# A change to a kernel

A Trainium2 kernel in raw Bass. Each change is traced through the code before it is run; then its result is given, and at the end why.

## The inputs

From the reference program:

~~~python
kernel_name = 'mk_perceiver_d2_seqx_r8_4ee678'
~~~

The reference program's inputs, by name, type and shape:

~~~text
x: float32 [2, 128, 128]
ctx_1024: float32 [2, 2048, 128]
L0_xattn_Wq: float32 [128, 128]
L0_xattn_bq: float32 [128]
L0_xattn_Wk: float32 [128, 128]
L0_xattn_bk: float32 [128]
L0_xattn_Wv: float32 [128, 128]
L0_xattn_bv: float32 [128]
L0_xattn_Wo: float32 [128, 128]
L0_xattn_bo: float32 [128]
L0_attn_Wq: float32 [128, 128]
L0_attn_Wk: float32 [128, 128]
L0_attn_Wv: float32 [128, 128]
L0_attn_Wb: float32 [16, 128]
L0_attn_bb: float32 [16]
L0_attn_Wo: float32 [128, 128]
L0_attn_bo: float32 [128]
L0_attn_scale: float32 [128]
L0_ffn_signatures_raw: float32 [64, 128]
L0_ffn_knot_values: float32 [8]
L0_ffn_temperature: float32 [1]
L0_ffn_compress_w1: float32 [128, 32]
L0_ffn_compress_b1: float32 [32]
L0_ffn_compress_w2: float32 [32, 2]
L0_ffn_compress_b2: float32 [2]
L0_ffn_spline_w1: float32 [64, 2, 16]
L0_ffn_spline_b1: float32 [64, 16]
L0_ffn_spline_w2: float32 [64, 16, 1]
L0_ffn_spline_b2: float32 [64, 1]
L0_ffn_directions: float32 [64, 128]
L0_ffn_norm_gamma: float32 [128]
L0_ffn_norm_beta: float32 [128]
L0_ffn_output_scale: float32 [1]
L1_xattn_Wq: float32 [128, 128]
L1_xattn_Wkv: float32 [128, 256]
L1_attn_Wq: float32 [1024, 128]
L1_attn_Wk: float32 [1024, 128]
L1_attn_Wv: float32 [1024, 128]
L1_attn_Wa: float32 [1024, 128]
L1_attn_ba: float32 [1024]
L1_attn_Wb: float32 [16, 128]
L1_attn_bb: float32 [16]
L1_attn_Wg: float32 [1024, 128]
L1_attn_Wo: float32 [128, 1024]
L1_attn_qcw: float32 [1024, 1, 4]
L1_attn_qcb: float32 [1024]
L1_attn_kcw: float32 [1024, 1, 4]
L1_attn_kcb: float32 [1024]
L1_attn_vcw: float32 [1024, 1, 4]
L1_attn_vcb: float32 [1024]
L1_attn_ln_w: float32 [64]
L1_attn_ln_b: float32 [64]
L1_ffn_Wg: float32 [128, 8]
L1_ffn_We: float32 [8, 128, 128]
L1_ffn_be: float32 [8, 128]
~~~

## The kernel

This version passes the check below. Parts that the changes do not touch are left out, as marked.

~~~python
from contextlib import ExitStack
import concourse.bass as bass
from concourse import mybir
ALU = mybir.AluOpType
ACT = mybir.ActivationFunctionType
F32 = mybir.dt.float32
BF16 = mybir.dt.bfloat16
I32 = mybir.dt.int32
AX_X = mybir.AxisListType.X
ARENA2 = 15680
P = 128
B = 2
# ... lines 13 to 25 left out
C, C_N = columns(("ident", P), ("causal", P), ("head_of", H), ("cos", 8), ("sin", 8), ("first8", 8),
# ... lines 27 to 33 left out
WA1S, WA1S_N = columns(("b", P), ("qcw", 32), ("qcb", 8), ("kcw", 32), ("kcb", 8), ("vcw", 32), ("vcb", 8),
                       ("lnw", 8), ("lnb", 8), ("ba", 8), ("bb", 1))
WF1, WF1_N = columns(("g", 8), ("e", 1024), ("be", P))
def perceiver_kernel(nc, ins, out):
    with ExitStack() as ctx:
# ... lines 39 to 43 left out
        ident = cst[:, C["ident"]]
        X = sb("X", [P, B, P])
# ... lines 46 to 48 left out
        early = sb("early", [P, WX0_N + WA0_N + WF0_N + WX1_N])
# ... lines 50 to 53 left out
        wa1s = sb("wa1s", [P, WA1S_N])
        wf1 = sb("wf1", [P, WF1_N])
        small = sb("small", [P, 256])
        work = sb("work", [P, 1024])
        banks = ctx.enter_context(nc.psum_tensor("banks", [P, 8, 512], F32))
# ... lines 59 to 74 left out
        Qf = sb("Qf", [P, 3, B * P])
# ... lines 76 to 95 left out
        decay = take(2 * P).rearrange("p (n t) -> p n t", n=2)
# ... lines 97 to 116 left out
        par = take(B * 193).rearrange("p (b n) -> p b n", b=B)
# ... lines 118 to 127 left out
        s.update({n: sem(n) for n in ("in_ctx", "x1_wqk", "x1_wqk_in", "x1_q", "x1_q_in", "x1_scores", "x1_max",
                                      "x1_probs", "x1_turned", "x1_turned_act", "x1_turned_dve", "x1_u", "x1_u_in",
# ... lines 130 to 136 stand in the diff
        kq = ctxT[:, :].rearrange("p (blk c b n t) -> p blk c b n t", blk=8, c=NC, b=B, n=2)
        kN = arena[0:64, 0:1024]
# ... lines 139 to 141 left out
        GQ = arena[:, 8192:12288].rearrange("p (b c r s) -> p b c r s", b=B, c=NC, r=CH)
# ... lines 143 to 146 left out
        a1 = take(2048).rearrange("p (b t i) -> p b t i", b=B, t=P)
        pre = take(2 * NC * 17 * 8).rearrange("p (b c r i) -> p b c r i", b=B, c=NC, r=17)
# ... lines 149 to 162 stand in the diff
        P1 = Qf[:, 0, :].rearrange("p (b s i) -> p b s i", b=B, i=8)
        T1 = [Qf[:, 1 + n, :].rearrange("p (b r i) -> p b r i", b=B, r=CH) for n in range(2)]
        DUt = work[:, 0:1024]
        Ap = early[:, 2304:2496].bitcast(BF16).rearrange("p (i part n) -> p part n i", i=8, part=3)
        Ares = Qf[:, 0, 0:128].rearrange("p (n i) -> p n i", i=8)
        AEt = early[0:48, 1280:1792].bitcast(BF16)
        Gp = arena[:, 12288:15360].bitcast(BF16).rearrange("p (x nt part h) -> p x nt part h", x=4, nt=32, part=3)
        Gres = arena[:, 15360:16384].rearrange("p (m c nt h) -> p m c nt h", m=2, c=2, h=8)
        Gh = arena2[0:48, GH0:GH0 + 4096].bitcast(BF16).rearrange("p (g n) -> p g n", g=16)
# ... lines 172 to 178 stand in the diff
        place = [(u, k) for u, unit in enumerate(units) for k in range(len(unit))]
        convs = [n for n, (name, i) in enumerate(plan) if name in "kqv"]
# ... lines 181 to 186 left out
        gsig = D1all[:, 3072:3584].rearrange("p (n t) -> p n t", n=2)
        gatew = arena[:, 2048:4096].rearrange("p (b t i) -> p b t i", b=B, t=P)
        gateb = D1all[:, 3584:4096].rearrange("p (n t) -> p n t", n=2)
# ... lines 190 to 200 stand in the diff
        moe = small[:, 144:160].rearrange("p (b e) -> p b e", b=B)
        rest = small[:, 160:176].rearrange("p (b e) -> p b e", b=B)
# ... lines 203 to 208 left out
        class Count:
            def __init__(self, eng, name):
                self.eng, self.sem, self.n = eng, s[name], 0
            def link(self, ins):
                self.mark(ins)
                self.settle()
            def mark(self, ins):
                self.n += 1
                ins.then_inc(self.sem, 1)
            def settle(self):
                self.eng.wait_ge(self.sem, self.n)
# ... lines 220 to 275 left out
        def _(pool):
# ... lines 277 to 298 left out
            pool.tensor_tensor(sig[:, 0:8], up[:, 0:8], up[:, 8:16], ALU.subtract).then_inc(s["f0_sig"], 1)
            pool.wait_ge(s["f0_sig"], 1)
            plink(pool.tensor_tensor(dknot[:, 0:7], wf0[:, WF0["knots"]][:, 1:8], wf0[:, WF0["knots"]][:, 0:7],
# ... lines 302 to 307 stand in the diff
                y = conv[m % 8].rearrange("p (b c t) -> p c b t", b=B, c=NC)
                sig_ = csig[:, m % 4, :].rearrange("p (b c t) -> p c b t", b=B, c=NC)
                if name == "v":
                    dst = vb[:, :, :, i8].rearrange("p b (c t) -> p c b t", c=NC)
# ... lines 312 to 404 stand in the diff
            pe.wait_ge(s["in_wx0"], 16)
# ... lines 406 to 604 left out
            def add_gateb(k):
                pe.wait_ge(s["a1_gateb"], k + 1)
                for b in range(B):
                    m = pe.matmul(banks[:, 6, P * b:P * (b + 1)], gateb[:, k % 2, P * b:P * (b + 1)],
                                  wgo[:, 1024 + P * k:1024 + P * (k + 1)], start=(k == 0 and b == 0),
                                  stop=(k == 7 and b == 1))
                m.then_inc(s["a1_gateb_used"], 1)
            def gram(blk):
                pe.wait_ge(s["a1_silu"], 2 * blk + 2)
                for b in range(B):
                    for c4 in range(2):
                        for hp in range(2):
                            for m in range(4):
                                kqc = kq[64 * hp:64 * hp + 64, blk, 4 * c4 + m, b, :, :].rearrange("p n t -> p (n t)")
                                i = pe.matmul(banks[32 * m:32 * m + 32, 2 * b + hp,
                                                    32 * (8 * c4 + blk):32 * (8 * c4 + blk) + 32],
                                              kqc, kqc, start=True, stop=True)
                    if blk == 7:
                        i.then_inc(s["a1_gram"], 1)
            n = 0
            for u, unit in enumerate(units):
                if u >= 3:
                    done = sum(len(x) for x in units[:u - 2])
                    pe.wait_ge(s["a1_lin"], done)
                    if units[u - 3][0][0] in "kv":
                        pe.wait_ge(s["a1_conv"], sum(name in "kqv" for name, _ in plan[:done]))
                for name, i in unit:
                    w = wa1s[:, WA1S["b"]] if name == "b" else wgo[:, P * i:P * (i + 1)] if name == "g" else \
                        wa1[:, 1024 * "qkva".index(name) + P * i:1024 * "qkva".index(name) + P * (i + 1)]
# ... lines 634 to 647 stand in the diff
            placed = ("a1_gk", "a1_gq")
            def turn_gram(g):
                b, c4, half, n2 = g // 8, g // 4 % 2, g // 2 % 2, g % 2
                pe.wait_ge(s["a1_g2"], 2 * b + 2)
                pe.wait_ge(s["a1_g3"], 2 * b + 2)
# ... lines 653 to 658 left out
                i.then_inc(s["a1_gt"], 1)
            def spread_gram(g):
# ... lines 661 to 663 left out
                if g == 2:
                    pe.wait_ge(s["a1_g3"], 4)
# ... lines 666 to 671 left out
            for g in range(16):
                if g + 2 < 16:
                    turn_gram(g + 2)
# ... lines 675 to 682 stand in the diff
                        rows = slice(32 * b, 32 * b + 32)
                        for blk in range(8):
# ... lines 685 to 689 left out
                    i.then_inc(s["a1_ds"], 1)
                    for b in range(B):
                        for hp in range(2):
                            n = 8 * (NC * b + c)
                            i = pe.matmul(banks[64 * hp:64 * hp + 64, 2 + b, :],
# ... lines 695 to 708 stand in the diff
                            pair = [kq[64 * hp:64 * hp + 64, blk, c + n, b, :, :].rearrange("p n t -> p (n t)")
# ... lines 710 to 713 left out
                if c == 0:
                    pe.wait_ge(s["a1_pre"], 2)
# ... lines 716 to 720 left out
                if c >= 1:
                    pe.wait_ge(s["a1_s"], c)
# ... lines 723 to 730 left out
                pe.wait_ge(s["a1_xd"], c + 1)
                for i8 in range(8):
                    i = pe.transpose(banks[0:64, 2 + i8 // 4, P * (i8 % 4):P * (i8 % 4 + 1)],
# ... lines 734 to 740 stand in the diff
                    for hp in range(2):
                        for b in range(B):
                            q4 = 64 * hp + 32 * b
                            rows = slice(32 * b, 32 * b + 32)
                            i = pe.matmul(banks[q4:q4 + 32, 0, 64 * blk:64 * blk + 64], Gx[rows, 8 * hp + blk, :],
# ... lines 746 to 751 stand in the diff
                for i8 in range(8):
                    for hp in range(2):
                        half = slice(64 * hp, 64 * hp + 64)
                        i = pe.matmul(banks[half, 6, 64 * i8:64 * i8 + 64], SKn[half, i8:512:8], ident[half, half],
# ... lines 756 to 773 stand in the diff
            for b in range(B):
# ... lines 775 to 793 left out
        def _(act):
# ... lines 795 to 867 left out
            for n, (name, i) in enumerate(plan):
                act.wait_ge(s["a1_psum"], place_last[n] + 1)
                src = product(n)
                if name == "b":
                    act.activation(nb[:, :, :].rearrange("p b t -> p (b t)"), src, ACT.Sigmoid,
                                   bias=wa1s[:, WA1S["bb"]]).then_inc(s["a1_lin"], 1)
                elif name == "g":
                    if i >= 2:
# ... lines 876 to 889 stand in the diff
                        act.wait_ge(s["a1_silu"], m - 7)
                    act.activation(conv[m % 8], src, ACT.Identity, scale=wa1s[:, WA1S[name + "cw"]][:, 4 * i + 3:4 * i + 4],
                                   bias=wa1s[:, WA1S[name + "cb"]][:, i:i + 1]).then_inc(s["a1_lin"], 1)
# ... lines 893 to 897 left out
            for x in range(4):
                b, hp = divmod(x, 2)
                act.wait_ge(s["a1_gram"], b + 1)
                act.activation(Gp[:, 2 * b:2 * b + 2, :, 0, 8 * hp:8 * hp + 8],
                               banks[:, x, :].rearrange("p (c h nt) -> p c nt h", c=2, h=8), ACT.Copy
                               ).then_inc(s["a1_g1"], 1)
                act.wait_ge(s["a1_gres"], x + 1)
                act.activation(Gp[:, 2 * b:2 * b + 2, :, 1, 8 * hp:8 * hp + 8], Gres[:, x % 2], ACT.Copy
                               ).then_inc(s["a1_g2"], 1)
            def copy_gram(g):
                act.wait_ge(s["a1_gt"], g + 1)
                act.activation(Gh[:, g, :].rearrange("p (t m s) -> p t m s", t=8, m=4),
                               turned_gram(g), ACT.Copy).then_inc(s["a1_gt_act"], 1)
            act.wait_ge(s["a1_silu"], 24)
            copy_gram(1)
            for g in range(1, 16, 2):
                b, c4, half = g // 8, g // 4 % 2, g // 2 % 2
                if g + 2 < 16:
                    copy_gram(g + 2)
                act.wait_ge(s["a1_bc"], g + 1)
# ... lines 918 to 932 stand in the diff
                                   banks[:, :, :].bitcast(BF16)[0:48, 4, :].rearrange("p (i l) -> p i l", i=8), ACT.Copy
                                   ).then_inc(s["a1_ae_in"], 1)
# ... lines 935 to 944 stand in the diff
            act.wait_ge(s["f1_psum"], 3)
            act.activation(gatesT, banks[0:8, 5, 0:256], ACT.Copy).then_inc(s["f1_gatesT_in"], 1)
        @block.vector
        def _(dve):
            steps = Count(dve, "dve_steps")
            link = steps.link
            def inv_sqrt(v, y, t, u):
                link(dve.tensor_scalar(t.bitcast(I32), v.bitcast(I32), 1, None, ALU.logical_shift_right))
                link(dve.tensor_scalar(y.bitcast(I32), t.bitcast(I32), -1.0, float(0x5F3759DF), ALU.mult, ALU.add))
                for _ in range(3):
                    link(dve.tensor_tensor(t, y, v, ALU.mult))
                    link(dve.scalar_tensor_tensor(u, t, -0.5, y, ALU.mult, ALU.mult))
                    link(dve.scalar_tensor_tensor(y, u, 1.5, y, ALU.add, ALU.mult))
# ... lines 958 to 986 left out
                    i = dve.tensor_scalar(Qm[part][:, hh, :], P0, cst[:, C["half"]][:, hh:hh + 1], None, ALU.mult)
# ... lines 988 to 1119 left out
                i = dve.scalar_tensor_tensor(h2[:, b, :], hx[:, b, :], small[:, 44 + b:45 + b], wa0[:, WA0["scale"]],
                                             ALU.mult, ALU.mult)
# ... lines 1122 to 1211 left out
            for n, (name, i8) in enumerate(plan):
# ... lines 1213 to 1215 left out
                    dve.tensor_scalar(nbf, nbf, -1.0 / 64, None, ALU.mult).then_inc(s["a1_beta"], 1)
# ... lines 1217 to 1220 left out
                elif n in convs[1::2]:
                    dve.wait_ge(s["a1_lin"], n + 1)
# ... lines 1223 to 1232 left out
                            link(i)
            dve.wait_ge(s["a1_beta"], 1)
            dve.wait_ge(s["a1_gateb_used"], 8)
            dve.tensor_tensor(X[:, :, :], X[:, :, :], banks[:, 6, 0:256].rearrange("p (b d) -> p b d", b=B), ALU.add).then_inc(s["x_ready"], 1)
            dve.tensor_copy(lanes[:, :], cst[0:48, C["lanes"]])
            for x in range(4):
                dve.wait_ge(s["a1_g1"], x + 1)
                if x >= 2:
                    dve.wait_ge(s["a1_g2"], x - 1)
                b, hp = divmod(x, 2)
                part = [Gp[:, 2 * b:2 * b + 2, :, n, 8 * hp:8 * hp + 8] for n in range(3)]
                dve.tensor_tensor(Gres[:, x % 2], banks[:, x, :].rearrange("p (c h nt) -> p c nt h", c=2, h=8),
                                  part[0], ALU.subtract).then_inc(s["a1_gres"], 1)
                dve.wait_ge(s["a1_gres"], x + 1)
                dve.wait_ge(s["a1_g2"], x + 1)
                dve.tensor_tensor(part[2], Gres[:, x % 2], part[1], ALU.subtract).then_inc(s["a1_g3"], 1)
            def copy_gram(g):
                dve.wait_ge(s["a1_gt"], g + 1)
                dve.tensor_copy(Gh[:, g, :].rearrange("p (t m s) -> p t m s", t=8, m=4),
                                turned_gram(g)).then_inc(s["a1_gt_dve"], 1)
            dve.wait_ge(s["a1_silu"], 24)
            copy_gram(0)
            for g in range(0, 16, 2):
                b, c4, half = g // 8, g // 4 % 2, g // 2 % 2
# ... lines 1257 to 1260 left out
                dve.tensor_tensor(GK[:, b, 4 * c4:4 * c4 + 4, 8 * half:8 * half + 8, :].rearrange("p m t s -> p t m s"),
                                  banks[:, (6, 7, 2, 3)[g % 4], :].rearrange("p (t m s) -> p t m s", t=8, m=4),
                                  w.to_broadcast([P, 8, 4, CH]), ALU.mult).then_inc(s["a1_gk"], 1)
            dve.wait_ge(s["a1_gk"], 8)
            def weights_k(c, r):
                return dve.tensor_tensor(WK[:, :, r, 1:r + 1, :], D1[c % 3][:, :, tri(r):tri(r) + r, :],
                                         GK[:, :, c, r, 0:r, None].to_broadcast([P, B, r, 8]), ALU.mult)
            def sum_output(c, r):
# ... lines 1269 to 1280 stand in the diff
                t = slice(CH * c, CH * (c + 1))
# ... lines 1282 to 1299 stand in the diff
                    if r < CH - 1:
# ... lines 1301 to 1318 stand in the diff
                if c < NC - 1:
# ... lines 1320 to 1326 stand in the diff
                if c < NC - 1:
                    dve.wait_ge(s["a1_dk"], c + 2)
                    for r in range(1, 8):
                        weights_k(c + 1, r)
                    dve.wait_ge(s["a1_xdT"], 2 * c + 2)
                    dve.tensor_copy(DUt[0:64, :].rearrange("p (l i) -> p i l", i=8)[:, 4:8, :],
                                    banks[0:64, 3, :].rearrange("p (i l) -> p i l", i=4)).then_inc(s["a1_dut_dve"], 1)
# ... lines 1334 to 1369 stand in the diff
            l = banks[:, 0, 0:16].rearrange("p (b e) -> p b e", b=B)
            link(dve.tensor_reduce(stat[:, 0, :], l, AX_X, ALU.max))
            dve.tensor_tensor(logit, l, over8(stat[:, 0, :]), ALU.subtract).then_inc(s["f1_shift"], 1)
# ... lines 1373 to 1417 left out
    half = ((t[:, None] // 8) % 2 == np.arange(2)[None, :]).astype(f)
# ... lines 1419 to 1472 left out
~~~

## The check

Each version is built for the chip and then run in the instruction-level simulator with its race detector on. The run must end, and the outputs must be finite and agree with the reference within bounds. A version can fail by a data race, a semaphore race, a deadlock, NaN or inf, wrong values, a read of memory that it has not written, or a refusal by the build. The simulator fills memory that was never written with NaN and refuses most reads of bytes that still belong to an earlier tile.

## Change 1, to the kernel above

~~~diff
--- before.py
+++ after.py
@@ -130,7 +130,8 @@
                                       "x1_out")})
         CH = 16
         NC = P // CH
-        EARLY = 13
+        AT = 8
+        WIDE = 13
         tri = lambda r: r * (r - 1) // 2
         wa1 = arena[:, 12288:16384]
         wgo = PT[:, :, :].rearrange("p n k -> p (n k)")
@@ -149,14 +150,17 @@
         O1 = take(2048).rearrange("p (b t i) -> p b t i", b=B, t=P)
         D1all = take(3 * B * 136 * 8)
         D1 = [D1all[:, 2176 * n:2176 * (n + 1)].rearrange("p (b n i) -> p b n i", b=B, i=8)
-              for n in (1, 2, 0)]
+              for n in (2, 1, 0)]
         nb = take(256).rearrange("p (b t) -> p b t", b=B)
         XD = [early[:, 512 * i:512 * (i + 1)].rearrange("p (i b s) -> p i b s", i=8, b=B)
               for i in range(2)]
         E1 = [take(B * 17 * 8).rearrange("p (b s i) -> p b s i", b=B, i=8)
               for _ in range(2)]
         np1 = early[:, 1024:1280].rearrange("p (b r i) -> p b r i", b=B, r=CH)
-        Osq = D1all[:, 2176:4224].rearrange("p (b t i) -> p b t i", b=B, t=P)
+        Osq = D1all[:, 0:2048].rearrange("p (b t i) -> p b t i", b=B, t=P)
+        LAST = CH * (NC - 1)
+        Osum = work[:, 0:256].rearrange("p (b t) -> p b t", b=B)
+        Osqsum = work[:, 256:512].rearrange("p (b t) -> p b t", b=B)
         Qflat = Qst[:, :, :, :, :].rearrange("p a h b q -> p (a h b q)").bitcast(F32)
         S1 = Qflat[:, 0:1024].rearrange("p (b n) -> p b n", b=B)
         S1d = Qflat[:, 1024:2048].rearrange("p (b n) -> p b n", b=B)
@@ -172,7 +176,7 @@
         lanes = sb("lanes", [48, P], BF16)
         units = [[("b", 0)]]
         for i in range(8):
-            units += [[("k", i), ("q", i)], [("g", i), ("a", i)]]
+            units += [[("k", i), ("q", i)], [("ag"[i // 4], 2 * (i % 4)), ("ag"[i // 4], 2 * (i % 4) + 1)]]
         for i in range(0, 8, 2):
             units += [[("v", i), ("v", i + 1)]]
         plan = [item for unit in units for item in unit]
@@ -190,11 +194,17 @@
         def turned_gram(g):
             return banks[:, :, :].bitcast(BF16)[0:48, (4, 5, 0, 1)[g % 4], :].rearrange(
                 "p (t m n s) -> p n t m s", t=8, m=4, n=2)[:, 0]
+        def weigh_q(eng, c, r):
+            rows = D1[c % 3][:, :, tri(r + 1):tri(r + 1) + r + 1, :]
+            return eng.tensor_tensor(rows, rows, GQ[:, :, c, r, 0:r + 1, None].to_broadcast([P, B, r + 1, 8]), ALU.mult)
+        def weigh_u(eng, c, r):
+            rows = D1[c % 3][:, :, tri(r + 1):tri(r + 1) + r + 1, :]
+            return eng.tensor_tensor(rows, rows, E1[c % 2][:, :, 1:r + 2, :], ALU.mult)
         s.update({n: sem(n) for n in ("a1_psum", "a1_lin", "a1_conv", "a1_sig", "a1_silu",
-                                      "a1_beta", "a1_gate", "a1_gateb", "a1_gateb_used", "a1_osum", "a1_cent", "a1_sq", "a1_og", "a1_y", "a1_a", "a1_gram", "a1_g1", "a1_gres", "a1_g2", "a1_g3", "a1_gt", "a1_gt_dve",
+                                      "a1_beta", "a1_gate", "a1_gateb", "a1_gateb_used", "a1_osum", "a1_part", "a1_cent", "a1_sq", "a1_og", "a1_y", "a1_a", "a1_gram", "a1_g1", "a1_gres", "a1_g2", "a1_g3", "a1_gt", "a1_gt_dve",
                                       "a1_gt_act", "a1_bc", "a1_gk",
                                       "a1_gq", "a1_kn", "a1_kn_in", "a1_gx", "a1_pre", "a1_ae", "a1_ae_in", "a1_abc",
-                                      "a1_dk", "a1_wk", "a1_u", "a1_ou", "a1_o", "a1_xd", "a1_xdT", "a1_dut_act",
+                                      "a1_dk", "a1_wk", "a1_u", "a1_ou", "a1_wq", "a1_ones", "a1_o", "a1_xd", "a1_xdT", "a1_dut_act",
                                       "a1_dut_dve", "a1_ds", "a1_s", "a1_sadd", "a1_sk", "a1_skn_act", "a1_skT",
                                       "a1_skT_read")})
         logit = small[:, 128:144].rearrange("p (b e) -> p b e", b=B)
@@ -302,6 +312,16 @@
                                      ALU.subtract))
             pool.memset(hT[32:33, :], 1.0).then_inc(s["f0_knots"], 1)
             pool.wait_ge(s["f0_knots"], 1)
+            def decay(c, r):
+                D = D1[c % 3]
+                return pool.tensor_tensor(D[:, :, tri(r):tri(r) + r - 1, :], D[:, :, tri(r - 1):tri(r - 1) + r - 1, :],
+                                          a1[:, :, CH * c + r - 1, None, :].to_broadcast([P, B, r - 1, 8]), ALU.mult)
+            def itself(c):
+                for r in range(1, CH + 1):
+                    i = pool.memset(D1[c % 3][:, :, tri(r) + r - 1, :], 1.0)
+                return i
+            a1c = a1.rearrange("p b (c r) i -> p (b c) r i", r=CH)
+            prec = pre.rearrange("p b c r i -> p (b c) r i")
             for m, n in enumerate(convs):
                 name, i8 = plan[n]
                 pool.wait_ge(s["a1_sig"], m + 1)
@@ -312,93 +332,76 @@
                 else:
                     dst = kq[:, i8, :, :, "kq".index(name), :]
                 pool.tensor_tensor(dst, y, sig_, ALU.mult).then_inc(s["a1_silu"], 1)
+                if m == 3:
+                    for par in range(2):
+                        plink(pool.memset(E1[par][:, :, 0, :], 1.0))
+                        plink(pool.memset(XD[par][:, :, :, :], 0.0))
+                    plink(pool.memset(pre[:, :, :, 0, :], 1.0))
+                    plink(itself(0))
+                if 8 <= m < 8 + CH - 1:
+                    if m == 8:
+                        pool.wait_ge(s["a1_lin"], plan.index(("a", 7)) + 1)
+                    else:
+                        psteps.settle()
+                    psteps.mark(decay(0, m - 6))
+            psteps.settle()
+            pool.memset(small[:, 251:252], 0.0).then_inc(s["a1_dk"], 1)
+            pool.wait_ge(s["a1_dk"], 1)
             pool.wait_ge(s["a1_gateb"], 8)
             pool.wait_ge(s["a1_silu"], 24)
             pool.wait_ge(s["a1_gate"], 8)
             pool.wait_ge(s["a1_gateb_used"], 8)
-            def decay(c, r):
-                D = D1[c % 3]
-                return pool.tensor_tensor(D[:, :, tri(r):tri(r) + r - 1, :], D[:, :, tri(r - 1):tri(r - 1) + r - 1, :],
-                                          a1[:, :, CH * c + r - 1, None, :].to_broadcast([P, B, r - 1, 8]), ALU.mult)
-            def decays(c):
-                for r in range(1, CH + 1):
-                    i = pool.memset(D1[c % 3][:, :, tri(r) + r - 1, :], 1.0)
-                plink(i)
-                for r in range(2, CH + 1):
-                    i = decay(c, r)
-                    if r < CH:
-                        plink(i)
-                i.then_inc(s["a1_dk"], 1)
-                pool.wait_ge(s["a1_dk"], c + 1)
-            decays(0)
             pool.wait_ge(s["a1_beta"], 1)
             for b in range(B):
                 i = pool.tensor_tensor(vb[:, b], vb[:, b], nb[:, b, :, None].to_broadcast([P, P, 8]), ALU.mult)
-            plink(i)
-            plink(pool.memset(pre[:, :, :, 0, :], 1.0))
-            a1c = a1.rearrange("p b (c r) i -> p (b c) r i", r=CH)
-            prec = pre.rearrange("p b c r i -> p (b c) r i")
-            for r in range(CH):
-                i = pool.tensor_tensor(prec[:, :, r + 1, :], prec[:, :, r, :], a1c[:, :, r, :], ALU.mult)
-                if r < CH - 1:
-                    plink(i)
             i.then_inc(s["a1_pre"], 1)
             pool.wait_ge(s["a1_pre"], 1)
+            plink(itself(1))
+            for k in range(CH):
+                i = pool.tensor_tensor(prec[:, :, k + 1, :], prec[:, :, k, :], a1c[:, :, k, :], ALU.mult)
+                if k < CH - 2:
+                    i = decay(1, k + 2)
+                if k == CH - 2:
+                    decay(1, CH).then_inc(s["a1_dk"], 1)
+                    pool.wait_ge(s["a1_dk"], 2)
+                else:
+                    plink(i)
             whole = prec[:, :, CH, :]
             plink(pool.tensor_copy(Ap[:, 0], whole))
             plink(pool.tensor_tensor(Ares, whole, Ap[:, 0], ALU.subtract))
             plink(pool.tensor_copy(Ap[:, 1], Ares))
-            plink(pool.tensor_tensor(Ap[:, 2], Ares, Ap[:, 1], ALU.subtract))
-            for par in range(2):
-                plink(pool.memset(E1[par][:, :, 0, :], 1.0))
-                plink(pool.memset(XD[par][:, :, :, :], 0.0))
-            def weigh_q(c, r):
-                rows = slice(tri(r + 1), tri(r + 1) + r + 1)
-                return pool.tensor_tensor(D1[c % 3][:, :, rows, :], D1[c % 3][:, :, rows, :],
-                                          GQ[:, :, c, r, 0:r + 1, None].to_broadcast([P, B, r + 1, 8]), ALU.mult)
-            pool.memset(XD[0][:, :, :, CH:CH + 1], 0.0).then_inc(s["a1_pre"], 1)
+            pool.tensor_tensor(Ap[:, 2], Ares, Ap[:, 1], ALU.subtract).then_inc(s["a1_pre"], 1)
             pool.wait_ge(s["a1_pre"], 2)
-            decays(1)
             pool.wait_ge(s["a1_gq"], 8)
             pool.wait_ge(s["a1_wk"], 1)
             for r in range(CH - 1):
-                i = weigh_q(0, r)
-            plink(i)
+                weigh_q(pool, 0, r)
+            pool.memset(small[:, 250:251], 0.0).then_inc(s["a1_wq"], 1)
             for c in range(NC):
-                rows = lambda r: D1[c % 3][:, :, tri(r + 1):tri(r + 1) + r + 1, :]
+                pool.wait_ge(s["a1_wq"], c + 1)
                 pool.wait_ge(s["a1_u"], c + 1)
-                if c < NC - 1:
-                    pool.wait_ge(s["a1_xd"], c + 1)
-                plink(weigh_q(c, CH - 1))
-                for r in range(CH):
-                    i = pool.tensor_tensor(rows(r), rows(r), E1[c % 2][:, :, 1:r + 2, :], ALU.mult)
-                    if r in (EARLY - 1, CH - 1):
-                        i.then_inc(s["a1_ou"], 1)
-                pool.wait_ge(s["a1_ou"], 2 * (c + 1))
+                for r in range(WIDE):
+                    i = weigh_u(pool, c, r)
+                i.then_inc(s["a1_ou"], 1)
+                pool.wait_ge(s["a1_ou"], c + 1)
                 if c + 1 < NC:
                     pool.wait_ge(s["a1_wk"], c + 2)
-                if c + 2 < NC:
-                    if c >= 1:
-                        pool.wait_ge(s["a1_o"], c)
+                    if c + 2 < NC:
+                        pool.wait_ge(s["a1_ones"], c + 1)
                     for r in range(1, CH + 1):
-                        i = pool.memset(D1[(c + 2) % 3][:, :, tri(r) + r - 1, :], 1.0)
-                    plink(i)
-                for r in range(1, CH + 1):
-                    last = None
-                    if c + 2 < NC and r >= 2:
-                        last = decay(c + 2, r)
-                        if r == CH:
-                            last.then_inc(s["a1_dk"], 1)
-                        else:
-                            psteps.mark(last)
-                    if c + 1 < NC and r < CH:
-                        weigh_q(c + 1, r - 1)
-                    if last is not None and r < CH:
-                        psteps.settle()
-                if c + 2 < NC:
-                    pool.wait_ge(s["a1_dk"], c + 3)
-                if c + 1 < NC:
-                    plink(pool.memset(small[:, 250:251], 0.0))
+                        if c + 2 < NC and r >= 2:
+                            i = decay(c + 2, r)
+                            if r == CH:
+                                i.then_inc(s["a1_dk"], 1)
+                            else:
+                                psteps.mark(i)
+                        if r < CH:
+                            weigh_q(pool, c + 1, r - 1)
+                        if c + 2 < NC and 2 <= r < CH:
+                            psteps.settle()
+                    if c + 2 < NC:
+                        pool.wait_ge(s["a1_dk"], c + 3)
+                    pool.memset(small[:, 250:251], 0.0).then_inc(s["a1_wq"], 1)
         @block.tensor
         def _(pe):
             pe.wait_ge(s["in_const"], 16)
@@ -634,14 +637,18 @@
                     pe.matmul(product(n), w, XT[:, :], start=True, stop=True).then_inc(s["a1_psum"], 1)
                     n += 1
                 name, i = unit[0]
-                if name == "k" and i >= 2:
-                    gram(i - 2)
-                if name == "g" and i >= 1:
+                if name == "k" and i >= 3:
+                    gram(i - 3)
+                if name == "g" and i >= 2:
+                    add_gateb(i - 2)
                     add_gateb(i - 1)
                 if name == "v" and i == 0:
+                    add_gateb(6)
                     add_gateb(7)
+                    gram(5)
+                if name == "v" and i == 2:
                     gram(6)
-                if name == "v" and i == 4:
+                if name == "v" and i == 6:
                     gram(7)
             half_banks = banks[:, :, :].bitcast(BF16)
             read = ("a1_gt_dve", "a1_gt_act")
@@ -675,8 +682,16 @@
                 spread_gram(g)
             pe.wait_ge(s["a1_gk"], 8)
             pe.wait_ge(s["a1_gq"], 8)
+            def turn_k(c, half):
+                if c < NC - 2:
+                    pe.wait_ge(s["a1_kn_in"], 3 * c + 1 + half)
+                    for blk in range(4 * half, 4 * half + 4):
+                        i = pe.transpose(banks[0:64, 7, P * (blk % 4):P * (blk % 4 + 1)],
+                                         kq[:, blk, c, :, :, :].rearrange("p b n t -> p (b n t)"), ident)
+                    i.then_inc(s["a1_kn"], 1)
             for c in range(NC - 1):
                 if c >= 1:
+                    pe.wait_ge(s["a1_kn_in"], 3 * c)
                     if c == 1:
                         pe.wait_ge(s["a1_ae_in"], 1)
                     for b in range(B):
@@ -695,14 +710,8 @@
                                           lanes[:, n:n + 1].to_broadcast([48, 64]),
                                           AEt[:, 512 * hp:512 * (hp + 1)], start=True, stop=True)
                     i.then_inc(s["a1_abc"], 1)
-                for half in range(2):
-                    if c + half > 0:
-                        pe.wait_ge(s["a1_kn_in"], 3 * c + half)
-                    for blk in range(4 * half, 4 * half + 4):
-                        i = pe.transpose(banks[0:64, 7, P * (blk % 4):P * (blk % 4 + 1)],
-                                         kq[:, blk, c, :, :, :].rearrange("p b n t -> p (b n t)"), ident)
-                    i.then_inc(s["a1_kn"], 1)
-                pe.wait_ge(s["a1_kn_in"], 3 * c + 2)
+                if c >= 1:
+                    pe.wait_ge(s["a1_kn_in"], 3 * c)
                 for blk in range(8):
                     for hp in range(2):
                         for b in range(B):
@@ -734,7 +743,8 @@
                                      XD[c % 2][:, i8, :, :], ident)
                     if i8 % 4 == 3:
                         i.then_inc(s["a1_xdT"], 1)
-                pe.wait_ge(s["a1_kn_in"], 3 * (c + 1))
+                turn_k(c, 0)
+                pe.wait_ge(s["a1_kn_in"], 3 * c + 1)
                 pe.wait_ge(s["a1_dut_act"], c + 1)
                 pe.wait_ge(s["a1_dut_dve"], c + 1)
                 for blk in range(8):
@@ -746,6 +756,7 @@
                                           DUt[rows, 512 * hp + 64 * blk:512 * hp + 64 * blk + 64],
                                           start=(c == 0 and blk == 0), stop=(blk == 7))
                 i.then_inc(s["a1_sk"], 1)
+                turn_k(c, 1)
                 pe.wait_ge(s["a1_skn_act"], c + 1)
                 if c >= 1:
                     pe.wait_ge(s["a1_skT_read"], c)
@@ -756,18 +767,15 @@
                                       start=True, stop=True)
                 i.then_inc(s["a1_skT"], 1)
             mean = cst[:, C["mean"]]
-            pe.wait_ge(s["a1_o"], NC)
-            for i8 in range(8):
-                i = pe.matmul(banks[:, 0, 0:256], mean, O1[:, :, :, i8], start=(i8 == 0), stop=(i8 == 7))
-            i.then_inc(s["a1_osum"], 1)
-            pe.wait_ge(s["a1_sq"], 1)
-            for i8 in range(8):
-                i = pe.matmul(banks[:, 1, 0:256], mean, Osq[:, :, :, i8], start=(i8 == 0), stop=(i8 == 7))
-            i.then_inc(s["a1_osum"], 1)
+            for n, (partial, bank, tokens) in enumerate(((Osum, 1, slice(0, LAST)), (Osqsum, 2, slice(0, LAST)),
+                                                         (Osum, 3, slice(LAST, P)), (Osqsum, 4, slice(LAST, P)))):
+                pe.wait_ge(s["a1_part"], n + 1)
+                pe.matmul(banks[:, bank, 0:256].rearrange("p (b t) -> p b t", b=B)[:, :, tokens], mean,
+                          partial[:, :, tokens], start=True, stop=True).then_inc(s["a1_osum"], 1)
             pe.wait_ge(s["a1_og"], 1)
             for b in range(B):
                 for i8 in range(8):
-                    i = pe.matmul(banks[:, 2, P * b:P * (b + 1)], O1[:, b, :, i8],
+                    i = pe.matmul(banks[:, 5, P * b:P * (b + 1)], O1[:, b, :, i8],
                                   wgo[:, 1024 + P * i8:1024 + P * (i8 + 1)], start=(i8 == 0), stop=(i8 == 7))
             i.then_inc(s["a1_y"], 1)
             transpose_xn(5)
@@ -876,14 +884,16 @@
                         act.wait_ge(s["a1_gate"], i - 1)
                         act.wait_ge(s["a1_gateb"], i - 1)
                     act.activation(gsig[:, i % 2, :], src, ACT.Sigmoid).then_inc(s["a1_lin"], 1)
+                    if i % 2:
+                        act.wait_ge(s["a1_lin"], n + 1)
+                        for k in (i - 1, i):
+                            if k >= 2:
+                                act.wait_ge(s["a1_gateb_used"], k - 1)
+                            act.activation(gateb[:, k % 2, :], gsig[:, k % 2, :], ACT.Copy,
+                                           scale=wa1s[:, WA1S["lnb"]][:, k:k + 1]).then_inc(s["a1_gateb"], 1)
                 elif name == "a":
                     act.activation(a1[:, :, :, i], src.rearrange("p (b t) -> p b t", b=B), ACT.Sigmoid,
                                    bias=wa1s[:, WA1S["ba"]][:, i:i + 1]).then_inc(s["a1_lin"], 1)
-                    act.wait_ge(s["a1_lin"], n)
-                    if i >= 2:
-                        act.wait_ge(s["a1_gateb_used"], i - 1)
-                    act.activation(gateb[:, i % 2, :], gsig[:, i % 2, :], ACT.Copy, scale=wa1s[:, WA1S["lnb"]][:, i:i + 1]
-                                   ).then_inc(s["a1_gateb"], 1)
                 else:
                     m = convs.index(n)
                     if m >= 8:
@@ -918,15 +928,24 @@
                 act.activation(GQ[:, b, 4 * c4:4 * c4 + 4, 8 * half:8 * half + 8, :].rearrange("p m t s -> p t m s"),
                                banks[:, (6, 7, 2, 3)[g % 4], :].rearrange("p (t m s) -> p t m s", t=8, m=4), ACT.Copy,
                                scale=0.125).then_inc(s["a1_gq"], 1)
-            for c in range(NC - 1):
-                for half in range(2):
+            def copy_k(c, half):
+                if c < NC - 2:
                     act.wait_ge(s["a1_kn"], 2 * c + half + 1)
                     act.activation(kN[:, 512 * half:512 * (half + 1)], banks[0:64, 7, :], ACT.Copy
                                    ).then_inc(s["a1_kn_in"], 1)
+            for c in range(NC - 1):
                 act.wait_ge(s["a1_gx"], c + 1)
                 for hp in range(2):
                     i = act.activation(arena[0:64, 1024 + 256 * hp:1280 + 256 * hp], banks[0:64, 1 + 6 * hp, 0:256], ACT.Copy)
                 i.then_inc(s["a1_kn_in"], 1)
+                if c + 2 < NC:
+                    if c >= 1:
+                        act.wait_ge(s["a1_o"], c)
+                    else:
+                        act.wait_ge(s["a1_pre"], 1)
+                    for r in range(1, CH + 1):
+                        i = act.activation(D1[(c + 2) % 3][:, :, tri(r) + r - 1, :], E1[0][:, :, 0, :], ACT.Copy)
+                    i.then_inc(s["a1_ones"], 1)
                 if c == 0:
                     act.wait_ge(s["a1_ae"], 1)
                     act.activation(AEt[:, :].rearrange("p (l i) -> p i l", i=8),
@@ -935,10 +954,13 @@
                 act.wait_ge(s["a1_xdT"], 2 * c + 1)
                 act.activation(DUt[0:64, :].rearrange("p (l i) -> p i l", i=8)[:, 0:4, :],
                                banks[0:64, 2, :].rearrange("p (i l) -> p i l", i=4), ACT.Copy).then_inc(s["a1_dut_act"], 1)
+                copy_k(c, 0)
                 act.wait_ge(s["a1_sk"], c + 1)
                 act.activation(SKn[:, :], banks[:, 0, :], ACT.Copy, scale=cst[:, C["q_scale"]]).then_inc(s["a1_skn_act"], 1)
-            act.wait_ge(s["a1_cent"], 1)
-            act.activation(Osq, O1, ACT.Square).then_inc(s["a1_sq"], 1)
+                copy_k(c, 1)
+            for n, tokens in enumerate((slice(0, LAST), slice(LAST, P))):
+                act.wait_ge(s["a1_cent"], n + 1)
+                act.activation(Osq[:, :, tokens, :], O1[:, :, tokens, :], ACT.Square).then_inc(s["a1_sq"], 1)
             copy_xT(5)
             act.wait_ge(s["f1_shift"], 1)
             act.activation(moe, logit, ACT.Exp).then_inc(s["f1_exp"], 1)
@@ -1269,12 +1291,33 @@
                 return dve.tensor_reduce(O1[:, :, CH * c + r, :],
                                          D1[c % 3][:, :, tri(r + 1):tri(r + 1) + r + 1, :].rearrange("p b s i -> p b i s"),
                                          AX_X, ALU.add)
+            def sum_lane(src, dst, tokens):
+                dve.tensor_reduce(dst[:, :, tokens], src[:, :, tokens, :], AX_X, ALU.add).then_inc(s["a1_part"], 1)
+            def step_states(c, step):
+                b, half = divmod(step % 4, 2)
+                part = slice(256 * half, 256 * (half + 1))
+                if step < 4:
+                    if step == 0:
+                        dve.wait_ge(s["a1_ds"], c)
+                    if c == 1:
+                        i = dve.tensor_copy(S1[:, b, part], banks[:, 4 + b, part])
+                    else:
+                        i = dve.tensor_tensor(S1[:, b, part], S1d[:, b, part], banks[:, 4 + b, part], ALU.add)
+                    if step == 3:
+                        i.then_inc(s["a1_sadd"], 1)
+                else:
+                    if step == 4:
+                        dve.wait_ge(s["a1_sadd"], c)
+                        dve.wait_ge(s["a1_abc"], c)
+                    i = dve.tensor_tensor(S1d[:, b, part], S1[:, b, part], banks[:, 2 + b, part], ALU.mult)
+                    if step == 7:
+                        i.then_inc(s["a1_s"], 1)
             dve.wait_ge(s["a1_dk"], 1)
             for r in range(1, CH):
                 i = weights_k(0, r)
             i.then_inc(s["a1_wk"], 1)
             dve.wait_ge(s["a1_wk"], 1)
-            dve.wait_ge(s["a1_pre"], 2)
+            dve.wait_ge(s["a1_pre"], 1)
             link(dve.tensor_copy(WK[:, :, :, 0, :], vb[:, :, 0:CH, :]))
             sk = banks[:, 6, :].rearrange("p (i b n t) -> p n b t i", i=8, b=B, n=2)
             for c in range(NC):
@@ -1282,18 +1325,18 @@
                 before = slice(CH * (c - 1), CH * c)
                 E = E1[c % 2]
                 if c >= 2:
-                    dve.wait_ge(s["a1_ou"], 2 * (c - 1))
+                    dve.wait_ge(s["a1_ou"], c - 1)
                 for r in range(CH):
                     steps.mark(dve.tensor_tensor(P1[:, :, 0:r + 1, :], E[:, :, 0:r + 1, :], WK[:, :, r, 0:r + 1, :], ALU.mult))
                     if c >= 1 and r == 0:
                         dve.tensor_tensor(T1[c % 2], sk[:, 1], pre[:, :, c, 1:CH + 1, :], ALU.mult
                                           ).then_inc(s["a1_skT_read"], 1)
-                    if c >= 1 and 3 <= r < 3 + CH - EARLY:
-                        if r == 3:
-                            dve.wait_ge(s["a1_ou"], 2 * c)
-                        i = sum_output(c - 1, EARLY + r - 3)
-                        if EARLY + r - 3 == CH - 1:
+                    if c >= 1 and 3 <= r < 3 + CH - WIDE:
+                        i = sum_output(c - 1, WIDE + r - 3)
+                        if WIDE + r - 3 == CH - 1:
                             i.then_inc(s["a1_o"], 1)
+                    if 1 <= c < NC - 1 and AT <= r < AT + 4:
+                        step_states(c, 2 * (r - AT))
                     steps.settle()
                     i = dve.tensor_reduce(E[:, :, r + 1, :], P1[:, :, 0:r + 1, :].rearrange("p b s i -> p b i s"),
                                           AX_X, ALU.add)
@@ -1301,18 +1344,17 @@
                         steps.mark(i)
                     else:
                         i.then_inc(s["a1_u"], 1)
+                    if c == NC - 1 and r == 7:
+                        dve.wait_ge(s["a1_o"], c)
+                        dve.wait_ge(s["a1_skT_read"], c - 1)
+                        dve.tensor_tensor(O1[:, :, before, :], O1[:, :, before, :], T1[(c - 1) % 2], ALU.add
+                                          ).then_inc(s["a1_o"], 1)
+                    if c == NC - 1 and r == 8:
+                        dve.wait_ge(s["a1_o"], NC)
+                        sum_lane(O1, Osum, slice(0, LAST))
                     if 1 <= c < NC - 1:
-                        if r == 8:
-                            dve.wait_ge(s["a1_ds"], c)
-                            if c == 1:
-                                j = dve.tensor_copy(S1, banks[:, 4:6, :])
-                            else:
-                                j = dve.tensor_tensor(S1, S1d, banks[:, 4:6, :], ALU.add)
-                            j.then_inc(s["a1_sadd"], 1)
-                        if r == 9:
-                            dve.wait_ge(s["a1_sadd"], c)
-                            dve.wait_ge(s["a1_abc"], c)
-                            dve.tensor_tensor(S1d, S1, banks[:, 2:4, :], ALU.mult).then_inc(s["a1_s"], 1)
+                        if AT <= r < AT + 4:
+                            step_states(c, 2 * (r - AT) + 1)
                     if r < CH - 1:
                         steps.settle()
                 dve.wait_ge(s["a1_u"], c + 1)
@@ -1320,7 +1362,7 @@
                     dve.tensor_tensor(XD[c % 2][:, :, :, 0:CH].rearrange("p i b s -> p b s i"),
                                       E[:, :, 1:CH + 1, :], D1[c % 3][:, :, tri(CH):tri(CH) + CH, :], ALU.mult
                                       ).then_inc(s["a1_xd"], 1)
-                if c >= 2:
+                if 2 <= c < NC - 1:
                     dve.wait_ge(s["a1_o"], c)
                     dve.wait_ge(s["a1_skT_read"], c - 1)
                     link(dve.tensor_tensor(O1[:, :, before, :], O1[:, :, before, :], T1[(c - 1) % 2], ALU.add))
@@ -1334,36 +1376,73 @@
                     for r in range(8, CH):
                         i = weights_k(c + 1, r)
                     i.then_inc(s["a1_wk"], 1)
+                    dve.wait_ge(s["a1_pre"], 2)
                     link(dve.tensor_tensor(np1, pre[:, :, c + 1, 0:CH, :],
                                            nb[:, :, CH * (c + 1):CH * (c + 2), None].to_broadcast([P, B, CH, 8]), ALU.mult))
-                    dve.wait_ge(s["a1_ou"], 2 * c + 1)
-                    for r in range(EARLY):
+                    dve.wait_ge(s["a1_wq"], c + 1)
+                    link(weigh_q(dve, c, CH - 1))
+                    for r in range(WIDE, CH):
+                        i = weigh_u(dve, c, r)
+                    steps.mark(i)
+                    dve.wait_ge(s["a1_ou"], c + 1)
+                    for r in range(WIDE):
                         sum_output(c, r)
+                    steps.settle()
                     dve.wait_ge(s["a1_skT"], c + 1)
                     link(dve.tensor_tensor(np1, sk[:, 0], np1, ALU.mult))
                     dve.wait_ge(s["a1_wk"], c + 2)
                     link(dve.tensor_tensor(WK[:, :, :, 0, :], np1, vb[:, :, CH * (c + 1):CH * (c + 2), :], ALU.add))
-            dve.wait_ge(s["a1_ou"], 2 * NC)
+            before, last = slice(0, LAST), slice(LAST, P)
+            def over_i(v, tokens):
+                return v.rearrange("p (b t) -> p b t", b=B)[:, :, tokens, None].to_broadcast(
+                    [P, B, tokens.stop - tokens.start, 8])
+            def centre(tokens, n):
+                dve.wait_ge(s["a1_osum"], n)
+                dve.tensor_tensor(O1[:, :, tokens, :], O1[:, :, tokens, :],
+                                  over_i(banks[:, n, 0:256], tokens), ALU.subtract).then_inc(s["a1_cent"], 1)
+            def deviation(tokens, n):
+                count = B * (tokens.stop - tokens.start)
+                v, y, t1, t2 = (Qflat[:, 256 * k:256 * k + count] for k in range(4))
+                dve.wait_ge(s["a1_osum"], n)
+                link(dve.tensor_scalar(v.rearrange("p (b t) -> p b t", b=B),
+                                       banks[:, n, 0:256].rearrange("p (b t) -> p b t", b=B)[:, :, tokens],
+                                       1e-5 / 4096, None, ALU.add))
+                inv_sqrt(v, y, t1, t2)
+                return y.rearrange("p (b t) -> p b t", b=B)
+            def normalise_lanes(tokens, y):
+                for b in range(B):
+                    i = dve.scalar_tensor_tensor(O1[:, b, tokens, :], O1[:, b, tokens, :], -1.0,
+                                                 y[:, b, :, None].to_broadcast([P, tokens.stop - tokens.start, 8]),
+                                                 ALU.mult, ALU.mult)
+                return i
+            def gate_lanes(tokens):
+                return dve.tensor_tensor(O1[:, :, tokens, :], O1[:, :, tokens, :], gatew[:, :, tokens, :], ALU.mult)
+            centre(before, 1)
+            dve.wait_ge(s["a1_wq"], NC)
+            link(weigh_q(dve, NC - 1, CH - 1))
+            for r in range(WIDE, CH):
+                i = weigh_u(dve, NC - 1, r)
+            link(i)
+            dve.wait_ge(s["a1_sq"], 1)
+            sum_lane(Osq, Osqsum, before)
+            dve.wait_ge(s["a1_ou"], NC)
             for r in range(CH):
                 i = sum_output(NC - 1, r)
             link(i)
-            dve.tensor_tensor(O1[:, :, t, :], O1[:, :, t, :], T1[(NC - 1) % 2], ALU.add).then_inc(s["a1_o"], 1)
-            dve.wait_ge(s["a1_o"], NC)
-            dve.wait_ge(s["a1_osum"], 1)
-            lanes_of = lambda v: v.rearrange("p (b t) -> p b t", b=B)[:, :, :, None].to_broadcast([P, B, P, 8])
-            dve.tensor_tensor(O1, O1, lanes_of(banks[:, 0, 0:256]), ALU.subtract).then_inc(s["a1_cent"], 1)
-            dve.wait_ge(s["a1_osum"], 2)
-            v, y, t1, t2 = (work[:, 256 * n:256 * (n + 1)] for n in range(4))
-            link(dve.tensor_scalar(v, banks[:, 1, 0:256], 1e-5 / 4096, None, ALU.add))
-            inv_sqrt(v, y, t1, t2)
-            dve.wait_ge(s["a1_sq"], 1)
-            for b in range(B):
-                i = dve.scalar_tensor_tensor(O1[:, b], O1[:, b], -1.0, lanes_of(y)[:, b], ALU.mult, ALU.mult)
-            link(i)
-            dve.tensor_tensor(O1, O1, gatew, ALU.mult).then_inc(s["a1_og"], 1)
+            link(dve.tensor_tensor(O1[:, :, last, :], O1[:, :, last, :], T1[(NC - 1) % 2], ALU.add))
+            sum_lane(O1, Osum, last)
+            y = deviation(before, 2)
+            centre(last, 3)
+            link(normalise_lanes(before, y))
+            dve.wait_ge(s["a1_sq"], 2)
+            sum_lane(Osq, Osqsum, last)
+            gate_lanes(before)
+            y = deviation(last, 4)
+            link(normalise_lanes(last, y))
+            gate_lanes(last).then_inc(s["a1_og"], 1)
             dve.wait_ge(s["a1_y"], 1)
             Xf = X[:, :, :].rearrange("p b d -> p (b d)")
-            link(dve.tensor_tensor(Xf, Xf, banks[:, 2, 0:256], ALU.add))
+            link(dve.tensor_tensor(Xf, Xf, banks[:, 5, 0:256], ALU.add))
             layer_norm(X, XN, s["xn_ready"])
             over8 = lambda v: v[:, :, None].to_broadcast([P, B, 8])
             dve.wait_ge(s["f1_psum"], 1)
~~~

### Trace

1. Hunks in diff order.
- Names: `EARLY` becomes `AT = 8`, `WIDE = 13`.
- `D1` order goes from (1, 2, 0) to (2, 1, 0). `Osq` moves to `D1all[:, 0:2048]`. New `Osum`, `Osqsum` sit in `work[:, 0:512]`.
- `units`: the pairs are a0a1 up to a6a7 beside k0 to k3, then g0g1 up to g6g7 beside k4 to k7.
- New helpers `weigh_q`, `weigh_u`; new semaphores `a1_part`, `a1_wq`, `a1_ones`.
- Pool: memsets, `itself(0)` and `decay(0, ·)` move into the convolution loop. `a1_pre` 1 now follows the `vb` product, and `a1_pre` 2 follows `Ap`. `a1_ou` counts once per chunk.
- PE: `gram`, `add_gateb` and `turn_k` are moved; four mean matmuls use banks 1 to 4; y uses bank 5.
- ACT: `gateb` is made at odd g; `copy_k`, the ones in D1 and a split `Square` are added.
- DVE: its start waits `a1_pre` 1 instead of 2. State updates are quartered, and the tail is split at `LAST` = 112.

2. D1 placement. `D1[0]` is now columns 4352:6528 of `D1all`, `D1[1]` is 2176:4352 and `D1[2]` is 0:2176. `gsig` (3072:3584) and `gateb` (3584:4096) lie in `D1[1]`. Does `itself(1)` hit them live? Pool first waits `a1_gateb` 8, `a1_silu` 24, `a1_gate` 8 and `a1_gateb_used` 8. This closes for those two. The definitions of `conv`, `csig` and `GH0` are left out, so their overlap with `D1[0]` cannot be settled. `D1[2]` keeps its old place.

3. Plan order. Indices: b 0; k0 1, q0 2, a0 3, a1 4; and so on to k3 13, q3 14, a6 15, a7 16; k4 17. At m = 8 Pool waits `a1_lin` 17. ACT reaches that before k4, whose sigmoid Pool has already awaited, so there is no cycle. `decay(0, m - 6)` runs r = 2 at m = 8 up to r = 16 at m = 22, each after `psteps.settle()` except the first, which follows `plink(itself(0))`. The trailing settle then precedes `a1_dk` 1.

4. Can gateb deadlock? At g1 ACT writes k = 0, 1 with no wait. At unit g2 PE runs `add_gateb(0)` and `(1)`, needing `a1_gateb` 1 and 2. At g3, k = 2 waits used 1 and k = 3 waits used 2. At g7, k = 6 waits used 5 and k = 7 waits 6; both are met by `add_gateb(4)` and `(5)` at unit g6. `add_gateb(6)` and `(7)` follow at v0, giving 8. Grams 0 to 4 go with k3 to k7, 5 with v0, 6 with v2 and 7 with v6. All eight are present, and the highest wait, silu 16, needs no v product later than v1, which PE issues before `gram(7)`. Closed.

5. `turn_k` counts on `a1_kn_in`. Per chunk ACT adds one after gx, then two in `copy_k` when c < 6. At c = 0: gx gives 1, half 0 waits 1, copy gives 2, half 1 waits 2, copy gives 3. At c = 3 the waits are 10 and 11, and chunk 4 starts with 12. At c = 6 the start wait is 18, gx gives 19, and the line `3 * c + 1` asks 19. ACT's `copy_k(c, 0)` needs `a1_kn` 2c + 1, which PE supplies before the work that raises `a1_sk`. No cycle.

6. ACT's ones. At c = 0 it waits `a1_pre` 1, which follows the plinked memset of `E1[0][:, :, 0, :]`; DVE writes only `E[:, :, r + 1, :]`. Input and output are both [P, B, 8]. For c ≥ 1, `a1_o` c means chunk c − 1's last read of that D1 slot is over. Pool decays wait `a1_ones` c + 1. Closed.

7. Pool's new precomputation, in order after the silu loop:
`i = pool.tensor_tensor(vb[:, b], ...)`, then `i.then_inc(s["a1_pre"], 1)`.
`itself(1)` and sixteen steps of `pre` with `decay(1, ·)` follow, the last decay giving `a1_dk` 2.
Then `plink(pool.tensor_copy(Ap[:, 0], whole))`, `plink(pool.tensor_tensor(Ares, whole, Ap[:, 0], ALU.subtract))`, `plink(pool.tensor_copy(Ap[:, 1], Ares))`, and `pool.tensor_tensor(Ap[:, 2], Ares, Ap[:, 1], ALU.subtract).then_inc(s["a1_pre"], 1)`.
So value 1 precedes every `Ares` access and value 2 follows them all. The matmul side still waits `a1_pre` 2 at c = 0, which protects `Ap`.

8. What did DVE's old wait on 2 protect, and does 1 suffice? For `vb` it does, and likewise for slot 0 of E1. `pre` is first read in `np1` after `dve.wait_ge(s["a1_pre"], 2)` at the end of c = 0. There remains scratch memory: `Ares = Qf[:, 0, 0:128]` and `P1 = Qf[:, 0, :].rearrange("p (b s i) -> p b s i", b=B, i=8)`. P1 has 256 columns: b = 0 is columns 0:128, b = 1 is 128:256. All of `Ares` is the b = 0 half of P1.

9. DVE from its start: it waits `a1_dk` 1, produces and waits `a1_wk` 1, waits `a1_pre` 1, links the `WK` copy, then at c = 0, r = 0 issues
`steps.mark(dve.tensor_tensor(P1[:, :, 0:r + 1, :], ...))`.
That writes columns 0:8 and 128:136 of `Qf[:, 0]`. At r = 1 it writes 0:16, and at r = 15 all of 0:128. The c = 0 loop waits only its own steps; `a1_ou`, `a1_o`, `a1_ds` and `a1_abc` are guarded by c ≥ 1 or more.

10. Is there another path from the last `Ares` read to those writes? `a1_dk` 2 is raised before `Ares`, and DVE asks for it only after `a1_u` 1. `a1_wq` 1 comes after `a1_pre` 2, but DVE first waits it after all sixteen rows. The `a1_gk` chain goes through DVE, ACT and PE gram work; the printed PE wait on `a1_pre` 2 stands after `a1_gk` 8 and gates nothing in DVE's c = 0 rows. In the other direction Pool asks for `a1_gq` 8 and `a1_wk` 1 only after `a1_pre` 2, so DVE's P1 writes are not held behind or ahead of `Ares`. The Trainium skill ("Trainium Architecture — The Big Picture") says engines run in parallel and synchronize only through semaphores. Pool's write and reads of `Ares` and DVE's write and reduce of P1 are therefore unordered. The gram work before DVE's start may make Pool finish first in time, which leaves values right but creates no order.

11. Remaining places. `step_states` quarter steps: step 0 waits `a1_ds` c and step 4 waits `a1_sadd` c, with r = 8 to 11 covering steps 0 to 7; S1d quarters come after. `a1_ou` is now 1 per chunk, and DVE's waits use c + 1, c − 1 and NC. In the tail, `centre(before, 1)` reads bank 1 after `a1_osum` 1; `a1_part` rises Osum, Osqsum, Osum, Osqsum in the order PE waits. `deviation` uses `Qflat[:, 0:1024]`, which is S1, last used by DVE at c = 6. No earlier fault shows in these.

12. Weighing. The D1 placement against unseen names is open, but the semaphore counts agree. The decisive fault is the weakened `dve.wait_ge(s["a1_pre"], 1)`: `Ares` and `P1` share `Qf[:, 0, 0:128]` with no semaphore between Pool and DVE. It is met in chunk 0, before any output, and the absence of order holds on every schedule. The forecast is a data race in SBUF.

Verdict before the run: it fails with a data race (chance of passing: 6 in 100).

### Result

The version failed with a data race.

~~~text
RaceCondition: Single-core race (core 0)
WRITE(Qf) without proper synchronization with prior op READ(Qf) which is Pool instruction #146, but this WRITE is only synchronized with Pool instructions through #95.
Prior Instruction I-386 :  PL TensorTensor wait:S[pool_steps]>=55 out=[dt.bfloat16@early_set+4640:[[5024, 128], [1, 16], [48, 8]]] in=[dt.float32@Qf_set:[[768, 128], [1, 128]], dt.bfloat16@early_set+4624:[[5024, 128], [1, 16], [48, 8]]] op=AluOpType.subtract  update:S[a1_pre]++1
Current Instruction I-6055 : DVE TensorTensor wait:S[dve_steps]>=215 out=[dt.float32@Qf_set:[[768, 128], [128, 2], [1, 8]]] in=[dt.float32@arena2_set+15104:[[15680, 128], [136, 2], [1, 8]], dt.float32@arena_set+12288:[[16384, 128], [2048, 2], [1, 8]]] op=AluOpType.mult  update:S[dve_steps]++1
~~~

## Trying a fix

Steps 8 to 10 found this. Pool I-386, #146, reads `Ares` in `Qf[:, 0, 0:128]` and raises `a1_pre` to 2; DVE I-6055 is the r = 0 `P1` write, ordered only through Pool #95. `Ares` needs columns outside `P1`; waiting for 2 would undo the early start.

~~~diff
--- before.py
+++ after.py
@@ -169,5 +169,5 @@
         DUt = work[:, 0:1024]
         Ap = early[:, 2304:2496].bitcast(BF16).rearrange("p (i part n) -> p part n i", i=8, part=3)
-        Ares = Qf[:, 0, 0:128].rearrange("p (n i) -> p n i", i=8)
+        Ares = Qf[:, 1, 0:128].rearrange("p (n i) -> p n i", i=8)
         AEt = early[0:48, 1280:1792].bitcast(BF16)
         Gp = arena[:, 12288:15360].bitcast(BF16).rearrange("p (x nt part h) -> p x nt part h", x=4, nt=32, part=3)
~~~

`Qf[:, 1, :]` is `T1[0]`, which DVE first writes at c = 2. DVE waits `a1_pre` 2 at the end of c = 0, so the last `Ares` read is ordered before that write. No count or space total changes. The risk is an earlier left-out user of `Qf[:, 1]`, likely finished as for `Qf[:, 0]`, or a second fault in the later chunks or the tail, where the printed counts agree. Chance of passing: 76 in 100.

The patched version passed the check.

The run confirms that with `Ares` in `Qf[:, 1, 0:128]` the check passes; the patched version was not run on a chip. The patch cures the fault: it removes the overlap and adds no wait, so the early start at `a1_pre` 1 stays. Nothing of the change is given up. That earlier users of `Qf[:, 1]` are left out was flagged as a likely-harmless risk; the run reports no fault there.

## Why change 1 failed

When two engines use the same scratch columns and at least one of the two accesses is a write, a chain of waits must put the earlier access before the later one. In the passing kernel DVE waited `a1_pre` 2, a memset issued after `plink` on `Ap[:, 2]`, so this overlap was ordered.

On a chip (not run) nothing orders the two either: the Trainium skill's architecture page calls unsynced access to the same memory a real hazard. How often harm would follow is not shown.

The trace in hindsight. The forecast was right, and steps 8 to 10 decided it; they hold. One phrase in step 4 is too strong: at g1 ACT does wait, on `a1_lin` `n + 1`. What is absent there is a wait on `a1_gateb_used`, so the conclusion on deadlock stands. Step 2 left open whether the new D1 placement overlaps `conv`, `csig` or `GH0`, whose definitions are left out; the patched version keeps that placement and passes, so the check finds no fault in it. No second fault showed.

To carry over. When a wait is lowered to an earlier count of the same semaphore, list every access the producer makes, or waits for from another engine or a DMA, between the two counts, scratch buffers included, and compare their columns with what the waiting engine, or any engine ordered through it, reads or writes before another wait covers those accesses. A pair of reads by two engines of the same SBUF columns needs no order.
